# A change to a kernel

A Trainium2 kernel in raw Bass for eight cores. Each change is traced through the code before it is run; then its result is given, and at the end why.

## The inputs

From the reference program:

~~~python
kernel_name = 'mk_flamingo_gated_d1_seqx_r4_1bb2ea'
~~~

The reference program's inputs, by name, type and shape, before any split over the cores:

~~~text
x: float32 [4, 512, 256]
ctx_1024: float32 [4, 1601, 256]
g_xattn: float32 [1]
g_ffn: float32 [1]
L0_xattn_wq: float32 [256, 256]
L0_xattn_bq: float32 [256]
L0_xattn_wk: float32 [256, 256]
L0_xattn_bk: float32 [256]
L0_xattn_wv: float32 [256, 256]
L0_xattn_bv: float32 [256]
L0_xattn_wo: float32 [256, 256]
L0_xattn_bo: float32 [256]
L0_ffn_Wr: float32 [256, 8]
L0_ffn_br: float32 [8]
L0_ffn_W1: float32 [8, 256, 1024]
L0_ffn_b1: float32 [8, 1024]
L0_ffn_W2: float32 [8, 1024, 256]
L0_ffn_b2: float32 [8, 256]
~~~

## The kernel

This version passes the check below. Parts that the changes do not touch are left out, as marked.

~~~python
import concourse.bass as bass
from concourse import mybir
from contextlib import ExitStack
fp32 = mybir.dt.float32
f32r = mybir.dt.float32r
bf16 = mybir.dt.bfloat16
ALU = mybir.AluOpType
ACT = mybir.ActivationFunctionType
AX = mybir.AxisListType
NCORES = 8
H = 16
def flamingo_rows(nc, x, ctxT, wq, wk, wv, wo, cols, rows, Wr, W1, W2, b2, out):
    D = b2.shape[1]
    E = b2.shape[0]
    DK = D // H
    KT = D // 128
    ST = x.shape[1] // D
    S = 128 * ST
    F = W1.shape[2] // KT
    FT = F // 128
    T = ctxT.shape[1] // KT
    EPS = 1e-5
    THRESH = 1e-9
    TW = T + T % 2
    NCH = 4
    CHUNK = [0] + [TW - (NCH - 1 - c) * (TW // NCH // 2 * 2) for c in range(NCH)]
    CW = max(CHUNK[c + 1] - CHUNK[c] for c in range(NCH))
    HALF_AT = CHUNK[NCH // 2]
    TP = 128
    TN = -(-T // TP)
    KPARTS = (0, 0, 1)
    QPARTS = (0, 1, 0)
    NB = len(KPARTS)
    SLOTS = 4
    HR_ = DK * SLOTS
    MAX_HI, MAX_LO = NB, SLOTS + NB
    HG = 2
    NG = H // HG
    GP = 128 // (HG * DK)
    STRIP = 32
    VC = DK + 1
    PAR = 128 // (HG * STRIP)
    STEPS = -(-TN // PAR)
    PR = 4
    BK, BQ, BV, B1 = 0, KT, 2 * KT, 3 * KT
    NCOLS = 3 * KT + E * FT
    BO, BR, GX, GF = 0, D, D + E, D + E + 1
    NROWS = D + E + 2
    def tile_rows(n):
        return min(TP, T - n * TP)
    def step_tiles(step):
        return range(PAR * step, min(PAR * step + PAR, TN))
    def chunk(c):
        return slice(CHUNK[c], CHUNK[c + 1])
    def width(c):
        return CHUNK[c + 1] - CHUNK[c]
    def real_width(c):
        return min(CHUNK[c + 1], T) - CHUNK[c]
    with ExitStack() as es:
        def buf(stack, name, shape, dt=fp32):
            return stack.enter_context(nc.sbuf_tensor(name, shape, dt))
        sems = {}
        def S_(name):
            if name not in sems:
                sems[name] = es.enter_context(nc.semaphore(name))
            return sems[name]
        psum = es.enter_context(nc.psum_tensor("psum", [128, 8 * 512], fp32))
        bank = [psum[:, 512 * i:512 * i + 512] for i in range(8)]
        slot = [psum[:, 0:1024], psum[:, 1024:2048]]
        pv_acc = bank[7]
        fold = buf(es, "fold", [128, HG * STRIP])
        ident_r = buf(es, "ident_r", [128, 128], f32r)
        warm_bf = buf(es, "warm_bf", [128, 128], bf16)
        cols_c = buf(es, "cols_c", [128, NCOLS + 128])
        ident = cols_c[:, NCOLS:NCOLS + 128]
# ... lines 76 to 90 left out
        wr_lo = buf(es, "wr_lo", [128, KT, E], f32r)
        b2_sb = buf(es, "b2_sb", [E, D])
        v_sb = buf(es, "v_sb", [128, TN, H, VC])
        o_sb = buf(es, "o_sb", [128, S])
        a_st = buf(es, "a_st", [128, ST, D])
        aT_hi = buf(es, "aT_hi", [128, KT, S], f32r)
        aT_lo = buf(es, "aT_lo", [128, KT, S], f32r)
        mx2 = buf(es, "mx2", [128, 2, ST, HG, NCH])
        mx = buf(es, "mx", [128, ST, HG])
        mpad = buf(es, "mpad", [128, ST, HG, HR_], f32r)
        rec = buf(es, "rec", [128, ST, HG])
        xs, zz, z2, gate, mean, tau_k, root, size_r, half_c = [
            buf(es, n, [128, ST, E]) for n in ("xs", "zz", "z2", "gate", "mean", "tau_k", "root", "size_r", "half_c")]
        ranked = buf(es, "ranked", [128, ST, E])
        powers, sums, carry = [buf(es, n, [128, 2, ST, E]) for n in ("powers", "sums", "carry")]
        br_half = buf(es, "br_half", [128, E])
        tau, total = [buf(es, n, [128, ST, 1]) for n in ("tau", "total")]
        gT = buf(es, "gT", [E, S])
        early = ExitStack()
        ctx_raw = buf(early, "ctx_raw", [128, KT * TW])
        cT_hi = buf(early, "cT_hi", [128, KT, TW], f32r)
# ... lines 112 to 126 left out
        NKEEP = 1
        HR = 4
        att = ExitStack()
        k_st = buf(att, "k_st", [128, NG, TW], f32r)
        q_st = buf(att, "q_st", [128, NG, S], f32r)
        prob = [buf(att, f"prob{i}", [128, PAR, HG, S]) for i in range(PR)]
        att.close()
        w1.append([buf(es, "w1_hi1", [128, KT, F], f32r), buf(es, "w1_lo1", [128, KT, F], f32r)])
        w2.append([buf(es, "w2_hi1", [128, FT, D], f32r), buf(es, "w2_lo1", [128, FT, D], f32r)])
# ... lines 136 to 139 left out
        JOBS = [("x",), ("k", 0, 0), ("k", 1, 0), ("q",), ("k", 0, 1), ("v", 0), ("v", 1), ("k", 0, 2), ("k", 0, 3),
                ("k", 1, 1), ("k", 1, 2), ("k", 1, 3), ("v", 2), ("v", 3), ("v", 4), ("v", 5), ("v", 6)]
        NJ = len(JOBS)
        RING = 4
        job_at = {job: i for i, job in enumerate(JOBS)}
        LOWS = [job for job in JOBS if job[0] != "v"]
        low_at = {job: i for i, job in enumerate(LOWS)}
        def wait_low(eng, job):
            eng.wait_ge(S_("low_made"), low_at[job] + 1)
        def stack_k(eng, g, first, end, done):
            m, hp = divmod(g, GP)
            eng.wait_ge(S_("rows_set"), g + 2)
            for j in range(NB):
                eng.dma_start(k_st[j:128:SLOTS, g, CHUNK[first]:CHUNK[end]].bitcast(fp32),
                              kp[KPARTS[j]][hp:128:GP, m, CHUNK[first]:CHUNK[end]].bitcast(fp32))\
                   .then_inc(S_(done), 16)
        def stack_q(eng, m):
            eng.wait_ge(S_("rows_set"), 1)
            for j in range(NB):
                eng.dma_start(q_st[j:128:SLOTS, GP * m:GP * m + GP, :].bitcast(fp32),
                              qp[QPARTS[j]][:, m, :].bitcast(fp32))\
                   .then_inc(S_(f"q_in{m}"), 16)
        def wait_k(eng, g, c):
            eng.wait_ge(S_(f"k_in0_{c}" if g == 0 else f"k_in{g}"), 16 * NB)
        def wait_q(eng, m):
            eng.wait_ge(S_(f"q_in{m}"), 16 * NB)
        def ring_bank(job):
            return bank[4 + job_at[job] % RING]
        UNITS = ST * NCH
        LEAD, TURN_AFTER = 4, 2
        def units(g, first, end):
            order = [(st, c) for c in range(NCH) for st in range(ST)]
            return [("unit", g, *u, i) for i, u in enumerate(order)][first:end] if g < NG else []
        def with_turn(g, more):
            return more + units(g + 1, 0, TURN_AFTER) + [("turn", g)] + units(g + 1, TURN_AFTER, LEAD)
        PRO = with_turn(0, units(0, 0, UNITS))
        ITEM_PLAN = ((1, 1), (0, 1), (0, 0), (1, 0), (1, 1), (1, 0), (1, 1))
        NORM_AT, TURNED_AT = 2, 5
        GK = NG // KT
        def group_items(g):
            queue = with_turn(g + 1, units(g + 1, LEAD, UNITS)) if g + 1 < NG else []
            steps = []
            for first, second in ITEM_PLAN:
                steps.append((queue[:first], queue[first:first + second]))
                queue = queue[first + second:]
            assert not queue
            if g:
                steps[NORM_AT][0].insert(0, ("output", g - 1))
                if g % GK == 0:
                    steps[TURNED_AT][1].append(("attn", g // GK - 1))
            return steps
        ITEMS = [group_items(g) for g in range(NG)]
        THROUGH = PRO + [item for steps in ITEMS for first, second in steps for item in first + second] \
            + [("output", NG - 1), ("attn", KT - 1)]
        pos_of = {item: i for i, item in enumerate(THROUGH)}
        LAST_OUTPUT = pos_of["output", NG - 1]
        def slot_of(item):
            return slot[0] if pos_of[item] >= LAST_OUTPUT else slot[pos_of[item] % 2]
        def score_bank(gs, h):
            return bank[4 + (HG * gs + h) % 3]
        def slot_needs(item):
            p = pos_of[item]
            return p if p >= LAST_OUTPUT else p - 1
        def raw_chunk(c):
            return ctx_raw[:, KT * CHUNK[c]:KT * CHUNK[c + 1]].rearrange("p (k t) -> p k t", k=KT)
        def ctx_lo(eng, c):
            eng.wait_ge(S_(f"c_hi{c}"), 1)
            eng.tensor_tensor(cT_lo[:, :, chunk(c)], raw_chunk(c), cT_hi[:, :, chunk(c)].bitcast(fp32),
                              ALU.subtract).then_inc(S_(f"c_lo{c}"), 1)
        SPLIT_STEPS = 2
        def split_maxima(eng):
            return [
                lambda: eng.tensor_copy(mpad[:, :, :, MAX_HI], mx[:, :, :]),
                lambda: eng.tensor_tensor(mpad[:, :, :, MAX_LO], mx[:, :, :], mpad[:, :, :, MAX_HI].bitcast(fp32),
                                          ALU.subtract)]
        LAG_V = 1
        PV_AFTER = [[gs - LAG_V] if gs >= LAG_V else [] for gs in range(NG * STEPS)]
        PIECES = 8
        LO_PIECES = 4
        W_FIRST = 2
        LO_FIRST = NG - LO_PIECES
        NH = E * FT
        LAG = 3
        WARM_START, WARM_KEYS, WARM_TURN, WARM_NORM, WARM_SPLIT = 80, 6, 7, 32, 4
        ROUTE_AT = 5
        GATE_STEPS = 22
        ROOT_STEP = 11
        GATES_AT = 18
        ADD_AT = {max(GATES_AT + 5 + e, 0 if e < NKEEP else (e + 1) * FT + LAG + 1): e for e in range(E - 1)}
        def expert_out(e, i):
            return bank[(3, 1)[i]][:, 0:D] if e == E - 1 else bank[2 + e % 2][:, D * i:D * i + D]
        def hi_piece(e, q):
            dst = (w1 if q < PIECES // 2 else w2)[e % 2][0]
            src = (w1_raw if q < PIECES // 2 else w2_raw)[e % 2]
            n = KT * F // (PIECES // 2)
            o = q % (PIECES // 2) * n
            return [t.rearrange("p a b -> p (a b)")[:, o:o + n] for t in (dst, src)]
        def lo_part(e, q):
            dst, raw = hi_piece(e, q)
            n = KT * F // (PIECES // 2)
            o = q % (PIECES // 2) * n
            lo = (w1 if q < PIECES // 2 else w2)[e % 2][1].rearrange("p a b -> p (a b)")[:, o:o + n]
            return lo, raw, dst
        def wait_lo(eng, e, second):
            if e == 0:
                eng.wait_ge(S_("we_lo_first"), LO_PIECES if second else LO_PIECES // 2)
            else:
                eng.wait_ge(S_("we_lo"), (e - 1) * PIECES + (PIECES if second else PIECES // 2))
        def lo_piece(e, q):
            i = 0 if q < LO_PIECES // 2 else 1
            n = KT * F // (LO_PIECES // 2)
            o = q % (LO_PIECES // 2) * n
            return [t.rearrange("p a b -> p (a b)")[:, o:o + n]
                    for t in ((w1, w2)[i][e % 2][1], (w1_raw, w2_raw)[i][e % 2], (w1, w2)[i][e % 2][0])]
        with nc.Block() as block:
            @block.sync
            def _(eng):
                def load_chunk(c):
                    eng.dma_start(raw_chunk(c)[:, :, 0:real_width(c)],
                                  ctxT[:, KT * CHUNK[c]:KT * (CHUNK[c] + real_width(c))]
                                  .rearrange("p (k t) -> p k t", k=KT)).then_inc(S_(f"ctx_in{c}"), 16)
                def load_w(n, w):
                    eng.dma_start(w_raw[n][:, :, :].rearrange("p k n -> p (k n)"), w)\
                       .then_inc(S_(f"w{n}_in"), 16)
# ... lines 264 to 285 left out
                def first_k(c, parts):
                    for j in parts:
                        eng.dma_start(k_st[j:128:SLOTS, 0, chunk(c)].bitcast(fp32),
                                      kp[KPARTS[j]][0:128:GP, 0, chunk(c)].bitcast(fp32))\
                           .then_inc(S_(f"k_in0_{c}"), 16)
                def first_k_hi(c):
                    eng.wait_ge(S_("proj_read"), job_at["k", 0, c] + 1)
                    first_k(c, [j for j in range(NB) if KPARTS[j] == 0])
                def first_k_lo(c):
                    wait_low(eng, ("k", 0, c))
                    first_k(c, [j for j in range(NB) if KPARTS[j] == 1])
# ... lines 297 to 324 left out
            def _(eng):
# ... lines 326 to 335 left out
                def set_rows(g):
                    eng.memset(k_st[:, g, :].bitcast(fp32), -1.0).then_inc(S_("rows_set"), 1)
# ... lines 338 to 340 left out
                def inverse_deviation(n):
                    eng.wait_ge(S_("var_made"), n + 1)
                    eng.tensor_tensor(rstd[:, :], vpe[:, :], neg_half[:, :], ALU.pow).then_inc(S_("rstd_made"), 1)
                def weight_lo(n):
                    eng.wait_ge(S_(f"w{n}_hi"), 1)
                    eng.tensor_tensor(w_lo[n][:, :, :], w_raw[n][:, :, :], w_hi[n][:, :, :].bitcast(fp32),
                                      ALU.subtract).then_inc(S_(f"w{n}_split"), 1)
                inverse_deviation(0)
                weight_lo("v")
                ctx_lo(eng, 3)
                set_rows(1)
                eng.wait_ge(S_("cols_in"), 16)
                eng.tensor_copy(ident_r[:, :], ident[:, :]).then_inc(S_("ident_made"), 1)
                eng.tensor_tensor(fold[:, :], ident[:, 0:HG * STRIP], ident[:, HG * STRIP:128], ALU.add)\
                   .then_inc(S_("ident_made"), 1)
                for g in range(2, NG):
                    set_rows(g)
                weight_lo("o")
                def expert_lo(e, q):
                    dst, raw, hi = lo_piece(e, q)
                    eng.wait_ge(S_("we_hi"), e * PIECES + (q + 1) * PIECES // LO_PIECES)
                    eng.tensor_tensor(dst, raw, hi.bitcast(fp32), ALU.subtract).then_inc(S_("we_lo_first"), 1)
                for g in range(1, NG):
                    eng.wait_ge(S_("mx_made"), g + 1)
# ... lines 365 to 374 left out
            def _(eng):
                def weight_hi(n):
                    eng.wait_ge(S_(f"w{n}_in"), 16)
                    eng.activation(w_hi[n][:, :, :], w_raw[n][:, :, :], ACT.Copy).then_inc(S_(f"w{n}_hi"), 1)
                def ctx_hi(c):
                    eng.wait_ge(S_(f"ctx_in{c}"), 16)
                    eng.activation(cT_hi[:, :, chunk(c)], raw_chunk(c), ACT.Copy).then_inc(S_(f"c_hi{c}"), 1)
# ... lines 382 to 424 left out
                eng.activation(tg[:, :], rows_b[:, GX:GX + 2], ACT.Tanh).then_inc(S_("tanh_made"), 1)
                eng.activation(wr_hi[:, :, :], wr_raw[:, :, :], ACT.Copy).then_inc(S_("wr_hi"), 1)
                for n in range(2, 7):
                    evacuate(("v", n))
                def expert_hi(e, q):
                    dst, raw = hi_piece(e, q)
                    eng.wait_ge(S_(f"w{1 if q < PIECES // 2 else 2}_in{e % 2}"), (e // 2 + 1) * 16)
                    if e >= 2:
                        eng.wait_ge(S_("h_made" if q < PIECES // 2 else "y_made"), (e - 1) * FT)
                    eng.activation(dst, raw, ACT.Copy).then_inc(S_("we_hi"), 1)
                def copy_output(g):
                    eng.wait_ge(S_("pv_step"), (g + 1) * STEPS)
                    if g:
                        eng.wait_ge(S_("slot_made"), pos_of["output", g - 1] + 1)
                    eng.activation(o_sb[:, :], pv_acc[:, 0:S], ACT.Copy).then_inc(S_("o_copied"), 1)
                def attn_hi(k):
                    eng.wait_ge(S_("slot_made"), pos_of["attn", k] + 1)
                    eng.activation(aT_hi[:, k, :], slot_of(("attn", k))[:, 0:S], ACT.Identity,
                                   bias=cols_c[:, BV + k:BV + k + 1]).then_inc(S_("attn_hi"), 1)
                piece = 0
                for g in range(NG):
                    for step in range(STEPS):
                        gs = g * STEPS + step
                        eng.wait_ge(S_("scores_made"), gs + 1)
                        tiles = step_tiles(step)
                        r = tile_rows(tiles[0])
                        for h in range(HG):
                            eng.activation(prob[gs % PR][0:r, 0:len(tiles), h, :],
                                           score_bank(gs, h)[0:r, 0:S * len(tiles)]
                                           .rearrange("p (n s) -> p n s", s=S), ACT.Exp, scale=float(DK) ** -0.5)\
                               .then_inc(S_("exp_made"), 1)
                        for item in ITEMS[g][step][1]:
                            if item[0] == "attn":
                                attn_hi(item[1])
                        if g and step == LAG_V - 1:
                            copy_output(g - 1)
                        if g >= W_FIRST and step % 2 == 0 and piece < PIECES:
                            expert_hi(0, piece)
                            piece += 1
                copy_output(NG - 1)
                attn_hi(KT - 1)
                for k in range(KT):
                    eng.wait_ge(S_("y_turned"), k + 1)
                    eng.activation(xT_hi[:, k, :], bank[k][:, 0:S], ACT.Copy).then_inc(S_("y_hi"), 1)
                def keep(e):
                    eng.wait_ge(S_("y_made"), (e + 1) * FT)
                    eng.activation(y_keep[e][:, :, :].rearrange("p i d -> p (i d)"), bank[2 + e % 2], ACT.Copy)\
                       .then_inc(S_("y_kept"), 1)
# ... lines 473 to 489 left out
            def _(eng):
# ... lines 491 to 500 left out
                def normalise(n):
                    eng.wait_ge(S_("rstd_made"), n + 1)
                    for i in range(ST):
                        eng.tensor_scalar(xn[:, i, :], x_sb[:, i, :], mv[:, i, 0:1], rstd[:, i:i + 1],
                                          ALU.subtract, ALU.mult).then_inc(S_("xn_made"), 1)
# ... lines 506 to 523 left out
                def ctx_hi(c):
                    eng.wait_ge(S_(f"ctx_in{c}"), 16)
                    if c == NCH - 1:
                        eng.wait_ge(S_("pad_made"), 1)
                    eng.tensor_copy(cT_hi[:, :, chunk(c)], raw_chunk(c)).then_inc(S_(f"c_hi{c}"), 1)
# ... lines 529 to 547 left out
                def prepare_routes():
                    eng.wait_ge(S_("tanh_made"), 1)
                    eng.wait_ge(S_("wr_hi"), 1)
                    eng.tensor_tensor(wr_lo[:, :, :], wr_raw[:, :, :], wr_hi[:, :, :].bitcast(fp32), ALU.subtract)\
                       .then_inc(S_("wr_split"), 1)
                    eng.tensor_scalar(br_half[:, :], rows_b[:, BR:BR + E], 0.5, None, ALU.mult)\
                       .then_inc(S_("br_halved"), 1)
                def maximum(g, st, c, u):
                    item = ("unit", g, st, c, u)
                    eng.wait_ge(S_("slot_made"), pos_of[item] + 1)
                    if u == 0 and g >= 2:
                        eng.wait_ge(S_("mx_made"), g - 1)
                    eng.tensor_reduce(mx2[:, g % 2, st, :, c],
                                      slot_of(item).rearrange("p (h t) -> p h t", h=HG)[:, :, 0:real_width(c)],
                                      AX.X, ALU.max).then_inc(S_("slot_read"), 1)
                    if u == UNITS - 1:
                        eng.wait_ge(S_("slot_read"), pos_of[item] + 1)
                        if g > 1:
                            eng.wait_ge(S_("late_m_step"), (g - 1) * SPLIT_STEPS)
                        eng.tensor_reduce(mx[:, :, :], mx2[:, g % 2, :, :, :], AX.X, ALU.max).then_inc(S_("mx_made"), 1)
                    if g == 0 and u == UNITS - 1:
                        eng.wait_ge(S_("mx_made"), 1)
                        eng.wait_ge(S_("mpad_zero"), 1)
                        for i, step in enumerate(split_maxima(eng)):
                            step().then_inc(S_("m_step"), 1)
                            if i + 1 < SPLIT_STEPS:
                                eng.wait_ge(S_("m_step"), i + 1)
                def maxima_in(g):
                    item = ("turn", g)
                    eng.wait_ge(S_("slot_made"), pos_of[item] + 1)
                    eng.tensor_tensor(q_st[:, g, :], slot_of(item)[:, 0:S], q_st[:, g, :].bitcast(fp32), ALU.add)\
                       .then_inc(S_("slot_read"), 1)
                    if g == 0:
                        prepare_routes()
                def divide(g):
                    item = ("output", g)
                    eng.wait_ge(S_("slot_made"), pos_of[item] + 1)
                    turned = slot_of(item)[:, 0:ST * HG * STRIP].rearrange("p (i h c) -> p i h c", i=ST, h=HG)
                    eng.reciprocal(rec[:, :, :], turned[:, :, :, DK]).then_inc(S_("rec_made"), 1)
                    eng.wait_ge(S_("rec_made"), g + 1)
                    eng.tensor_tensor(
                        a_st[:, :, g * HG * DK:(g + 1) * HG * DK].rearrange("p i (h c) -> p i h c", h=HG),
                        turned[:, :, :, 0:DK],
                        rec[:, :, :].rearrange("p i (h a) -> p i h a", a=1).broadcast_to([128, ST, HG, DK]),
                        ALU.mult).then_inc(S_("slot_read"), 1)
                def attn_lo(k):
                    item = ("attn", k)
                    eng.wait_ge(S_("attn_hi"), k + 1)
                    eng.scalar_tensor_tensor(aT_lo[:, k, :], slot_of(item)[:, 0:S], cols_c[:, BV + k:BV + k + 1],
                                             aT_hi[:, k, :].bitcast(fp32), ALU.add, ALU.subtract)\
                       .then_inc(S_("slot_read"), 1)
                def maximum_at(g, u):
                    maximum(*units(g, u, u + 1)[0][1:])
                maximum_at(0, 0)
# ... lines 602 to 615 left out
                maxima_in(0)
                for u in range(TURN_AFTER, LEAD):
                    maximum_at(1, u)
                READ = dict(unit=maximum, turn=maxima_in, output=divide, attn=attn_lo)
                for kind, *more in THROUGH[len(PRO):]:
                    if (kind, *more) == ("output", NG - 1):
                        eng.scalar_tensor_tensor(
                            xn[:, :, :], rows_b[:, BO:BO + D].rearrange("p (a d) -> p a d", a=1)
                            .broadcast_to([128, ST, D]), tg[:, 0:1], x_sb[:, :, :], ALU.mult, ALU.add)\
# ... lines 625 to 638 left out
                def expert_lo(e, q):
                    dst, raw, hi = lo_part(e, q)
                    eng.wait_ge(S_("we_hi"), e * PIECES + q + 1)
                    eng.tensor_tensor(dst, raw, hi.bitcast(fp32), ALU.subtract).then_inc(S_("we_lo"), 1)
# ... lines 643 to 744 left out
                def gates_on(j):
                    if j >= ROUTE_AT:
                        next(gates_in_steps, None)
                def copy_gates():
                    eng.wait_ge(S_("gates_turned"), 1)
                    eng.tensor_copy(gT[:, :], bank[1][0:E, 0:S]).then_inc(S_("gT_made"), 1)
                def bias_rows():
                    eng.wait_ge(S_("bias_made"), 1)
                    eng.tensor_tensor(x_sb[:, :, :].rearrange("p i d -> p (i d)"),
                                      x_sb[:, :, :].rearrange("p i d -> p (i d)"), bank[0], ALU.add)\
                       .then_inc(S_("x_added"), ST)
                def add_expert(e, i, src):
                    eng.wait_ge(S_("x_added"), ST * e + i + 1)
                    op = eng.scalar_tensor_tensor(x_sb[:, i, :], src, gate[:, i, e:e + 1], x_sb[:, i, :],
                                                  ALU.mult, ALU.add)
                    op.then_inc(S_("x_added"), 1)
                def add_kept(e):
                    eng.wait_ge(S_("y_kept"), e + 1)
                    for i in range(ST):
                        add_expert(e, i, y_keep[e][:, i, :])
                def add_rows(e):
                    eng.wait_ge(S_("y_made"), (e + 1) * FT)
                    for i in range(ST):
                        add_expert(e, i, expert_out(e, i))
# ... lines 769 to 787 left out
            def _(eng):
                def stay_warm(n, dst, rows):
                    for _ in range(n):
                        last = eng.matmul(dst[:, 0:rows.shape[1]], rows[:, 0:128], rows, start=True, stop=True)
                    return last
                def three(out_ap, lhs, rhs, clear=True):
                    n = 0
                    for k in range(KT):
                        for a, c in ((0, 0), (0, 1), (1, 0)):
                            op = eng.matmul(out_ap, lhs(a, k), rhs(c, k), start=(n == 0 and clear),
                                            stop=(n == 3 * KT - 1), skip_group_check=True)
                            n += 1
                    return op
# ... lines 801 to 840 left out
                def wait_slot(item):
                    if slot_needs(item) > 0:
                        eng.wait_ge(S_("slot_read"), slot_needs(item))
                def max_unit(g, st, c, u):
                    item = ("unit", g, st, c, u)
                    if u == 0:
                        wait_q(eng, g // GP)
                    if u == 0 or g == 0 and st == 0:
                        wait_k(eng, g, c)
                    wait_slot(item)
                    for h in range(HG):
                        rows = slice(HR_ * h, HR_ * h + HR_)
                        last = eng.matmul(slot_of(item)[:, 512 * h:512 * h + width(c)],
                                          q_st[rows, g, 128 * st:128 * st + 128], k_st[rows, g, chunk(c)],
                                          start=True, stop=True)
                    last.then_inc(S_("slot_made"), 1)
                def turn_max(g):
                    item = ("turn", g)
                    eng.wait_ge(S_("ident_made"), 2)
                    if g == 0:
                        eng.wait_ge(S_("m_step"), SPLIT_STEPS)
                    else:
                        eng.wait_ge(S_("late_m_step"), g * SPLIT_STEPS)
                    wait_slot(item)
                    for i in range(ST):
                        last = eng.matmul(slot_of(item)[:, 128 * i:128 * i + 128],
                                          mpad[:, i, :, :].rearrange("p h r -> p (h r)"), ident_r[:, :],
                                          start=True, stop=True)
                    last.then_inc(S_("slot_made"), 1)
                def turn_output(g):
                    item = ("output", g)
                    eng.wait_ge(S_("o_copied"), g + 1)
                    wait_slot(item)
                    w = HG * STRIP
                    for i in range(ST):
                        last = eng.matmul(slot_of(item)[:, w * i:w * i + w], o_sb[:, 128 * i:128 * i + 128],
                                          fold[:, :], start=True, stop=True)
                    last.then_inc(S_("slot_made"), 1)
                def turn_attn(k):
                    item = ("attn", k)
                    eng.wait_ge(S_("slot_read"), pos_of["output", GK * k + GK - 1] + 1)
                    wait_slot(item)
                    for i in range(ST):
                        last = eng.transpose(slot_of(item)[:, 128 * i:128 * i + 128],
                                             a_st[:, i, 128 * k:128 * k + 128], ident[:, :])
                    last.then_inc(S_("slot_made"), 1)
                MAKE = dict(unit=max_unit, turn=turn_max, output=turn_output, attn=turn_attn)
                eng.wait_ge(S_("warm_set"), 1)
                stay_warm(WARM_START, bank[0], warm_bf[:, :])
                def unit_at(g, u):
                    max_unit(*units(g, u, u + 1)[0][1:])
# ... lines 892 to 938 left out
                def scores(gs):
                    g, step = divmod(gs, STEPS)
                    if gs:
                        eng.wait_ge(S_("exp_made"), HG * gs - 1)
                    for t, n in enumerate(step_tiles(step)):
                        for h in range(HG):
                            rows = slice(HR_ * h, HR_ * h + HR_)
                            last = eng.matmul(score_bank(gs, h)[0:tile_rows(n), S * t:S * t + S],
                                              k_st[rows, g, n * TP:n * TP + tile_rows(n)], q_st[rows, g, :],
                                              start=(t == 0), stop=True, skip_group_check=True)
                    last.then_inc(S_("scores_made"), 1)
                def weigh_v(gs):
                    g, step = divmod(gs, STEPS)
                    if step == 0 and g:
                        eng.wait_ge(S_("o_copied"), g)
                    eng.wait_ge(S_("exp_made"), HG * (gs + 1))
                    for n in step_tiles(step):
                        for h in range(HG):
                            o = STRIP * (HG * (n % PAR) + h)
                            last = eng.matmul(pv_acc[o:o + VC, 0:S], v_sb[0:tile_rows(n), n, g * HG + h, :],
                                              prob[gs % PR][0:tile_rows(n), n % PAR, h, :],
                                              start=(n < PAR), stop=(n >= TN - PAR))
                    last.then_inc(S_("pv_step"), 1)
                def out_project(k):
                    eng.wait_ge(S_("attn_hi"), k + 1)
                    for a, c in ((0, 0), (0, 1), (1, 0)):
                        if a == 1:
                            eng.wait_ge(S_("slot_read"), pos_of["attn", k] + 1)
                        for i in range(ST):
                            last = eng.matmul(bank[2][:, D * i:D * i + D],
                                              (aT_hi, aT_lo)[a][:, k, 128 * i:128 * i + 128],
                                              (wo_hi, wo_lo)[c][:, k, :],
                                              start=(k == 0 and i == 0 and (a, c) == (0, 0)),
                                              stop=(k == KT - 1 and a == 1), skip_group_check=True)
                    return last
                eng.wait_ge(S_("proj_read"), NJ)
                for gs in range(NG * STEPS):
                    g, step = divmod(gs, STEPS)
                    if step == 0:
                        eng.wait_ge(S_("slot_read"), pos_of["turn", g] + 1)
                    scores(gs)
                    for item in ITEMS[g][step][0]:
                        MAKE[item[0]](*item[1:])
                    for done in PV_AFTER[gs]:
                        weigh_v(done)
                    for item in ITEMS[g][step][1]:
                        MAKE[item[0]](*item[1:])
                eng.wait_ge(S_("slot_read"), LAST_OUTPUT)
                eng.wait_ge(S_("wo_split"), 1)
                for gs in range(sum(PV_AFTER, [])[-1] + 1, NG * STEPS):
                    weigh_v(gs)
                warm_rows = wo_hi[:, 0, :]
                turn_output(NG - 1)
                for k in range(KT - 1):
                    out_project(k)
                turn_attn(KT - 1)
                stay_warm(WARM_TURN, bank[3], warm_rows)
                out_project(KT - 1).then_inc(S_("o_projected"), 1)
                stay_warm(WARM_NORM, bank[3], warm_rows)
# ... lines 998 to 1038 left out
                def route():
                    eng.wait_ge(S_("wr_split"), 1)
                    three(bank[0][0:E, 0:S], lambda a, k: (wr_hi, wr_lo)[a][:, k, :],
                          lambda a, k: (xT_hi, xT_lo)[a][:, k, :]).then_inc(S_("routed"), 1)
                def turn_logits():
                    eng.wait_ge(S_("logits_copied"), 1)
                    for i in range(ST):
                        last = eng.transpose(bank[1][:, E * i:E * i + E], gT[:, 128 * i:128 * i + 128],
                                             ident[0:E, 0:E])
                    last.then_inc(S_("logits_turned"), 1)
                def turn_gates():
                    eng.wait_ge(S_("gate_step"), GATE_STEPS)
                    for i in range(ST):
                        last = eng.transpose(bank[1][0:E, 128 * i:128 * i + 128], gate[:, i, :], ident[:, :])
                    last.then_inc(S_("gates_turned"), 1)
                def gated_bias():
                    eng.wait_ge(S_("gT_made"), 1)
                    for i in range(ST):
                        last = eng.matmul(bank[0][:, D * i:D * i + D], gT[:, 128 * i:128 * i + 128], b2_sb[:, :],
                                          start=(i == 0), stop=True, skip_group_check=True)
                    last.then_inc(S_("bias_made"), 1)
# ... lines 1060 to 1073 left out
def kernel(**inputs):
# ... lines 1075 to 1079 left out
    B, S, D = x.shape
    E, F = a["L0_ffn_b1"].shape
    DK = D // H
    PAIRS = 128 // DK // 2
    per_batch = NCORES // B
    rows_of = S // per_batch
    def across_heads(w):
        lead = w.shape[:-1]
        return np.moveaxis(w.reshape(*lead, D // 128, PAIRS, 2, DK), -3, -1).reshape(*lead, D)
    def by_partition(w):
        lead, (rows, n) = w.shape[:-2], w.shape[-2:]
        return np.moveaxis(w.reshape(*lead, rows // 128, 128, n), -3, -2).reshape(*lead, 128, rows // 128 * n)
    def by_chunk(c):
        n = c.shape[1]
        w = (n + n % 2) // 4 // 2 * 2
        first = n + n % 2 - 3 * w
        edges = [0, first, first + w, first + 2 * w, n]
        return np.concatenate([by_partition(c[:, i:j]) for i, j in zip(edges, edges[1:])], axis=1)
    def columns(v):
        return v.reshape(-1, 128).T
# ... lines 1100 to 1111 left out
    for core in range(NCORES):
# ... lines 1113 to 1117 left out
    args = {name[3:]: nc.dram_tensor(name, value.shape, mybir.dt.from_np(value.dtype), kind="ExternalInput").ap()
            for name, value in maps[0].items()}
    out = nc.dram_tensor("out", (rows_of, D), fp32, kind="ExternalOutput").ap()
# ... lines 1121 to 1125 left out
~~~

## The check

Each version is built for the chip and then run in the instruction-level simulator with its race detector on. The run must end, and the outputs must be finite and agree with the reference within bounds. A version can fail by a data race, a semaphore race, a deadlock, NaN or inf, wrong values, a read of memory that it has not written, or a refusal by the build. The simulator fills memory that was never written with NaN and refuses most reads of bytes that still belong to an earlier tile. The race detector takes semaphore waits and drains, with what follows from them, as order. Queue order serves between TensorE's matmuls and transposes, except in the row-tile case below; on another engine it does not order a compute instruction's write after an earlier compute instruction's read, whatever the distance. It also counts as data races, when nothing orders them, two engines on one PSUM bank and 32-partition quadrant, reads included; two matmuls from different row tiles of one tiling mode into one bank and quadrant; and two Pool instructions in which different Q7 cores both read or both write the same 16 partitions, the cores being counted from each operand's start partition. A wait on an engine's compute instruction covers its earlier compute instructions. Most reads of SBUF or PSUM bytes last written under another tensor's name are refused, padding included.

## Change 1, to the kernel above

~~~diff
--- before.py
+++ after.py
@@ -68,7 +68,8 @@
         bank = [psum[:, 512 * i:512 * i + 512] for i in range(8)]
         slot = [psum[:, 0:1024], psum[:, 1024:2048]]
         pv_acc = bank[7]
-        fold = buf(es, "fold", [128, HG * STRIP])
+        fold_v = buf(es, "fold_v", [128, HG, DK])
+        fold_sum = buf(es, "fold_sum", [128, HG, DK])
         ident_r = buf(es, "ident_r", [128, 128], f32r)
         warm_bf = buf(es, "warm_bf", [128, 128], bf16)
         cols_c = buf(es, "cols_c", [128, NCOLS + 128])
@@ -91,21 +92,20 @@
         wr_lo = buf(es, "wr_lo", [128, KT, E], f32r)
         b2_sb = buf(es, "b2_sb", [E, D])
         v_sb = buf(es, "v_sb", [128, TN, H, VC])
-        o_sb = buf(es, "o_sb", [128, S])
-        a_st = buf(es, "a_st", [128, ST, D])
         aT_hi = buf(es, "aT_hi", [128, KT, S], f32r)
         aT_lo = buf(es, "aT_lo", [128, KT, S], f32r)
         mx2 = buf(es, "mx2", [128, 2, ST, HG, NCH])
         mx = buf(es, "mx", [128, ST, HG])
         mpad = buf(es, "mpad", [128, ST, HG, HR_], f32r)
-        rec = buf(es, "rec", [128, ST, HG])
+        rec = buf(es, "rec", [128, S])
+        divided = buf(es, "divided", [128, S])
         xs, zz, z2, gate, mean, tau_k, root, size_r, half_c = [
             buf(es, n, [128, ST, E]) for n in ("xs", "zz", "z2", "gate", "mean", "tau_k", "root", "size_r", "half_c")]
         ranked = buf(es, "ranked", [128, ST, E])
         powers, sums, carry = [buf(es, n, [128, 2, ST, E]) for n in ("powers", "sums", "carry")]
         br_half = buf(es, "br_half", [128, E])
         tau, total = [buf(es, n, [128, ST, 1]) for n in ("tau", "total")]
-        gT = buf(es, "gT", [E, S])
+        gT = rec[0:E, :]
         early = ExitStack()
         ctx_raw = buf(early, "ctx_raw", [128, KT * TW])
         cT_hi = buf(early, "cT_hi", [128, KT, TW], f32r)
@@ -129,6 +129,8 @@
         att = ExitStack()
         k_st = buf(att, "k_st", [128, NG, TW], f32r)
         q_st = buf(att, "q_st", [128, NG, S], f32r)
+        NO = NG - 1
+        o_sb = buf(att, "o_sb", [128, NO, S])
         prob = [buf(att, f"prob{i}", [128, PAR, HG, S]) for i in range(PR)]
         att.close()
         w1.append([buf(es, "w1_hi1", [128, KT, F], f32r), buf(es, "w1_lo1", [128, KT, F], f32r)])
@@ -173,33 +175,45 @@
         def with_turn(g, more):
             return more + units(g + 1, 0, TURN_AFTER) + [("turn", g)] + units(g + 1, TURN_AFTER, LEAD)
         PRO = with_turn(0, units(0, 0, UNITS))
-        ITEM_PLAN = ((1, 1), (0, 1), (0, 0), (1, 0), (1, 1), (1, 0), (1, 1))
-        NORM_AT, TURNED_AT = 2, 5
+        ITEM_PLAN = ((1, 0), (1, 0), (1, 1), (0, 1), (1, 0), (1, 1), (1, 0))
+        FOLD_AT = (1, 3)
+        QUARTER = S // GP
         GK = NG // KT
         def group_items(g):
-            queue = with_turn(g + 1, units(g + 1, LEAD, UNITS)) if g + 1 < NG else []
+            queue = units(g + 1, LEAD, UNITS) + (units(g + 2, 0, TURN_AFTER) or [None] * TURN_AFTER) \
+                + [("turn", g + 1)] + units(g + 2, TURN_AFTER, LEAD) if g + 1 < NG else []
             steps = []
             for first, second in ITEM_PLAN:
-                steps.append((queue[:first], queue[first:first + second]))
-                queue = queue[first + second:]
+                here, queue = queue[:first + second], queue[first + second:]
+                steps.append(([item for item in here[:first] if item], [item for item in here[first:] if item]))
             assert not queue
-            if g:
-                steps[NORM_AT][0].insert(0, ("output", g - 1))
-                if g % GK == 0:
-                    steps[TURNED_AT][1].append(("attn", g // GK - 1))
+            if g == NG - 1:
+                for k in range(KT):
+                    steps[FOLD_AT[k]][0].append(("fold", k))
             return steps
         ITEMS = [group_items(g) for g in range(NG)]
         THROUGH = PRO + [item for steps in ITEMS for first, second in steps for item in first + second] \
-            + [("output", NG - 1), ("attn", KT - 1)]
+            + [("last", NG - 1)]
         pos_of = {item: i for i, item in enumerate(THROUGH)}
-        LAST_OUTPUT = pos_of["output", NG - 1]
+        LAST_FOLD = pos_of["last", NG - 1]
+        def folded(k):
+            return range(GK * k, min(GK * k + GK, NG - 1))
+        FIRST_FOLD = pos_of["fold", 0]
         def slot_of(item):
-            return slot[0] if pos_of[item] >= LAST_OUTPUT else slot[pos_of[item] % 2]
+            return slot[pos_of[item] % 2]
+        def slot_needs(item):
+            return pos_of[item] - 1
+        def sums_and_values(item, w):
+            sums, values = (1, 0) if item[0] == "last" else ((0, 1), (2, 0))[item[1]]
+            return bank[sums][:, 0:w], bank[values][:, 0:w]
+        LAST_BANKS = [4 + (HG * (NG - 1) * STEPS + i) % 3 for i in range(3)]
+        LAST_BANKS.insert(1, 3)
         def score_bank(gs, h):
+            if gs >= (NG - 1) * STEPS:
+                return bank[LAST_BANKS[(HG * (gs - (NG - 1) * STEPS) + h) % 4]]
             return bank[4 + (HG * gs + h) % 3]
-        def slot_needs(item):
-            p = pos_of[item]
-            return p if p >= LAST_OUTPUT else p - 1
+        def exps_before(gs):
+            return HG * (gs - 1) if gs > (NG - 1) * STEPS else HG * gs - 1
         def raw_chunk(c):
             return ctx_raw[:, KT * CHUNK[c]:KT * CHUNK[c + 1]].rearrange("p (k t) -> p k t", k=KT)
         def ctx_lo(eng, c):
@@ -216,11 +230,11 @@
         PV_AFTER = [[gs - LAG_V] if gs >= LAG_V else [] for gs in range(NG * STEPS)]
         PIECES = 8
         LO_PIECES = 4
-        W_FIRST = 2
+        W_FIRST, W_STEPS = 2, (2, 5)
         LO_FIRST = NG - LO_PIECES
         NH = E * FT
         LAG = 3
-        WARM_START, WARM_KEYS, WARM_TURN, WARM_NORM, WARM_SPLIT = 80, 6, 7, 32, 4
+        WARM_START, WARM_KEYS, WARM_COPY, WARM_TURN, WARM_NORM, WARM_SPLIT = 80, 6, 2, 8, 32, 4
         ROUTE_AT = 5
         GATE_STEPS = 22
         ROOT_STEP = 11
@@ -351,7 +365,12 @@
                 set_rows(1)
                 eng.wait_ge(S_("cols_in"), 16)
                 eng.tensor_copy(ident_r[:, :], ident[:, :]).then_inc(S_("ident_made"), 1)
-                eng.tensor_tensor(fold[:, :], ident[:, 0:HG * STRIP], ident[:, HG * STRIP:128], ALU.add)\
+                of_tile = [ident[:, HG * STRIP * n:HG * STRIP * (n + 1)].rearrange("p (h c) -> p h c", h=HG)
+                           for n in range(PAR)]
+                eng.tensor_tensor(fold_v[:, :, :], of_tile[0][:, :, 0:DK], of_tile[1][:, :, 0:DK], ALU.add)\
+                   .then_inc(S_("ident_made"), 1)
+                eng.tensor_tensor(fold_sum[:, :, :], of_tile[0][:, :, DK:VC].broadcast_to([128, HG, DK]),
+                                  of_tile[1][:, :, DK:VC].broadcast_to([128, HG, DK]), ALU.add)\
                    .then_inc(S_("ident_made"), 1)
                 for g in range(2, NG):
                     set_rows(g)
@@ -434,13 +453,9 @@
                     eng.activation(dst, raw, ACT.Copy).then_inc(S_("we_hi"), 1)
                 def copy_output(g):
                     eng.wait_ge(S_("pv_step"), (g + 1) * STEPS)
-                    if g:
-                        eng.wait_ge(S_("slot_made"), pos_of["output", g - 1] + 1)
-                    eng.activation(o_sb[:, :], pv_acc[:, 0:S], ACT.Copy).then_inc(S_("o_copied"), 1)
-                def attn_hi(k):
-                    eng.wait_ge(S_("slot_made"), pos_of["attn", k] + 1)
-                    eng.activation(aT_hi[:, k, :], slot_of(("attn", k))[:, 0:S], ACT.Identity,
-                                   bias=cols_c[:, BV + k:BV + k + 1]).then_inc(S_("attn_hi"), 1)
+                    if g >= NO:
+                        eng.wait_ge(S_("slot_made"), pos_of["fold", (g - NO) // GK] + 1)
+                    eng.activation(o_sb[:, g % NO, :], pv_acc[:, 0:S], ACT.Copy).then_inc(S_("o_copied"), 1)
                 piece = 0
                 for g in range(NG):
                     for step in range(STEPS):
@@ -453,16 +468,12 @@
                                            score_bank(gs, h)[0:r, 0:S * len(tiles)]
                                            .rearrange("p (n s) -> p n s", s=S), ACT.Exp, scale=float(DK) ** -0.5)\
                                .then_inc(S_("exp_made"), 1)
-                        for item in ITEMS[g][step][1]:
-                            if item[0] == "attn":
-                                attn_hi(item[1])
                         if g and step == LAG_V - 1:
                             copy_output(g - 1)
-                        if g >= W_FIRST and step % 2 == 0 and piece < PIECES:
+                        if g >= W_FIRST and step in W_STEPS and piece < PIECES:
                             expert_hi(0, piece)
                             piece += 1
                 copy_output(NG - 1)
-                attn_hi(KT - 1)
                 for k in range(KT):
                     eng.wait_ge(S_("y_turned"), k + 1)
                     eng.activation(xT_hi[:, k, :], bank[k][:, 0:S], ACT.Copy).then_inc(S_("y_hi"), 1)
@@ -579,23 +590,45 @@
                        .then_inc(S_("slot_read"), 1)
                     if g == 0:
                         prepare_routes()
-                def divide(g):
-                    item = ("output", g)
+                def parts_of_attn(k, rows):
+                    eng.tensor_scalar(aT_hi[rows, k, :], divided[rows, :], cols_c[rows, BV + k:BV + k + 1], None, ALU.add)\
+                       .then_inc(S_("attn_hi"), 1)
+                def low_of_attn(k, rows):
+                    eng.scalar_tensor_tensor(aT_lo[rows, k, :], divided[rows, :], cols_c[rows, BV + k:BV + k + 1],
+                                             aT_hi[rows, k, :].bitcast(fp32), ALU.add, ALU.subtract)\
+                       .then_inc(S_("slot_read"), 1)
+                def divide(k):
+                    item = ("fold", k)
+                    rows = slice(0, HG * DK * len(folded(k)))
+                    eng.wait_ge(S_("sums_made"), k + 1)
+                    sums, values = sums_and_values(item, S)
+                    eng.reciprocal(rec[rows, :], sums[rows, :]).then_inc(S_("rec_made"), 1)
+                    eng.wait_ge(S_("rec_made"), k + 1)
                     eng.wait_ge(S_("slot_made"), pos_of[item] + 1)
-                    turned = slot_of(item)[:, 0:ST * HG * STRIP].rearrange("p (i h c) -> p i h c", i=ST, h=HG)
-                    eng.reciprocal(rec[:, :, :], turned[:, :, :, DK]).then_inc(S_("rec_made"), 1)
-                    eng.wait_ge(S_("rec_made"), g + 1)
-                    eng.tensor_tensor(
-                        a_st[:, :, g * HG * DK:(g + 1) * HG * DK].rearrange("p i (h c) -> p i h c", h=HG),
-                        turned[:, :, :, 0:DK],
-                        rec[:, :, :].rearrange("p i (h a) -> p i h a", a=1).broadcast_to([128, ST, HG, DK]),
-                        ALU.mult).then_inc(S_("slot_read"), 1)
-                def attn_lo(k):
-                    item = ("attn", k)
+                    eng.tensor_tensor(divided[rows, :], values[rows, :], rec[rows, :], ALU.mult)\
+                       .then_inc(S_("o_divided"), 1)
+                    eng.wait_ge(S_("o_divided"), k + 1)
+                    parts_of_attn(k, rows)
                     eng.wait_ge(S_("attn_hi"), k + 1)
-                    eng.scalar_tensor_tensor(aT_lo[:, k, :], slot_of(item)[:, 0:S], cols_c[:, BV + k:BV + k + 1],
-                                             aT_hi[:, k, :].bitcast(fp32), ALU.add, ALU.subtract)\
-                       .then_inc(S_("slot_read"), 1)
+                    low_of_attn(k, rows)
+                def divide_last(g):
+                    item = ("last", g)
+                    w = HG * DK
+                    rows = slice(w * (g % GK), w * (g % GK) + w)
+                    eng.wait_ge(S_("sums_made"), KT + 1)
+                    sums, values = sums_and_values(item, QUARTER)
+                    eng.reciprocal(rec[:, 0:QUARTER], sums).then_inc(S_("rec_made"), 1)
+                    eng.wait_ge(S_("rec_made"), KT + 1)
+                    eng.wait_ge(S_("slot_made"), pos_of[item] + 1)
+                    for n in range(GP):
+                        of = slice(w * n, w * n + w)
+                        eng.tensor_tensor(divided[rows, QUARTER * n:QUARTER * n + QUARTER],
+                                          values[of, :], rec[of, 0:QUARTER], ALU.mult)\
+                           .then_inc(S_("o_divided"), 1)
+                    eng.wait_ge(S_("o_divided"), KT + GP)
+                    parts_of_attn(KT - 1, rows)
+                    eng.wait_ge(S_("attn_hi"), KT + 1)
+                    low_of_attn(KT - 1, rows)
                 def maximum_at(g, u):
                     maximum(*units(g, u, u + 1)[0][1:])
                 maximum_at(0, 0)
@@ -616,9 +649,9 @@
                 maxima_in(0)
                 for u in range(TURN_AFTER, LEAD):
                     maximum_at(1, u)
-                READ = dict(unit=maximum, turn=maxima_in, output=divide, attn=attn_lo)
+                READ = dict(unit=maximum, turn=maxima_in, fold=divide, last=divide_last)
                 for kind, *more in THROUGH[len(PRO):]:
-                    if (kind, *more) == ("output", NG - 1):
+                    if (kind, *more) == ("last", NG - 1):
                         eng.scalar_tensor_tensor(
                             xn[:, :, :], rows_b[:, BO:BO + D].rearrange("p (a d) -> p a d", a=1)
                             .broadcast_to([128, ST, D]), tg[:, 0:1], x_sb[:, :, :], ALU.mult, ALU.add)\
@@ -856,7 +889,7 @@
                     last.then_inc(S_("slot_made"), 1)
                 def turn_max(g):
                     item = ("turn", g)
-                    eng.wait_ge(S_("ident_made"), 2)
+                    eng.wait_ge(S_("ident_made"), 3)
                     if g == 0:
                         eng.wait_ge(S_("m_step"), SPLIT_STEPS)
                     else:
@@ -867,24 +900,34 @@
                                           mpad[:, i, :, :].rearrange("p h r -> p (h r)"), ident_r[:, :],
                                           start=True, stop=True)
                     last.then_inc(S_("slot_made"), 1)
-                def turn_output(g):
-                    item = ("output", g)
+                def fold_output(k):
+                    item = ("fold", k)
+                    sums, values = sums_and_values(item, S)
+                    eng.wait_ge(S_("slot_read"), FIRST_FOLD)
+                    if k:
+                        eng.wait_ge(S_("rec_made"), k)
+                    for dst, fold, done in ((sums, fold_sum, S_("sums_made")), (values, fold_v, S_("slot_made"))):
+                        for n, g in enumerate(folded(k)):
+                            eng.wait_ge(S_("o_copied"), g + 1)
+                            w = HG * DK
+                            last = eng.matmul(dst[w * n:w * n + w, :],
+                                              fold[:, :, :].rearrange("p h c -> p (h c)"), o_sb[:, g % NO, :],
+                                              start=True, stop=True, skip_group_check=True)
+                        last.then_inc(done, 1)
+                def fold_last(g):
+                    item = ("last", g)
+                    sums, values = sums_and_values(item, QUARTER)
+                    eng.wait_ge(S_("slot_read"), LAST_FOLD)
                     eng.wait_ge(S_("o_copied"), g + 1)
-                    wait_slot(item)
-                    w = HG * STRIP
-                    for i in range(ST):
-                        last = eng.matmul(slot_of(item)[:, w * i:w * i + w], o_sb[:, 128 * i:128 * i + 128],
-                                          fold[:, :], start=True, stop=True)
-                    last.then_inc(S_("slot_made"), 1)
-                def turn_attn(k):
-                    item = ("attn", k)
-                    eng.wait_ge(S_("slot_read"), pos_of["output", GK * k + GK - 1] + 1)
-                    wait_slot(item)
-                    for i in range(ST):
-                        last = eng.transpose(slot_of(item)[:, 128 * i:128 * i + 128],
-                                             a_st[:, i, 128 * k:128 * k + 128], ident[:, :])
-                    last.then_inc(S_("slot_made"), 1)
-                MAKE = dict(unit=max_unit, turn=turn_max, output=turn_output, attn=turn_attn)
+                    for dst, fold, done in ((sums, fold_sum, S_("sums_made")), (values, fold_v, S_("slot_made"))):
+                        for n in range(GP):
+                            w = HG * DK
+                            last = eng.matmul(dst[w * n:w * n + w, :],
+                                              fold[:, :, :].rearrange("p h c -> p (h c)"),
+                                              o_sb[:, g % NO, QUARTER * n:QUARTER * n + QUARTER],
+                                              start=True, stop=True, skip_group_check=True)
+                        last.then_inc(done, 1)
+                MAKE = dict(unit=max_unit, turn=turn_max, fold=fold_output)
                 eng.wait_ge(S_("warm_set"), 1)
                 stay_warm(WARM_START, bank[0], warm_bf[:, :])
                 def unit_at(g, u):
@@ -939,7 +982,7 @@
                 def scores(gs):
                     g, step = divmod(gs, STEPS)
                     if gs:
-                        eng.wait_ge(S_("exp_made"), HG * gs - 1)
+                        eng.wait_ge(S_("exp_made"), exps_before(gs))
                     for t, n in enumerate(step_tiles(step)):
                         for h in range(HG):
                             rows = slice(HR_ * h, HR_ * h + HR_)
@@ -960,10 +1003,11 @@
                                               start=(n < PAR), stop=(n >= TN - PAR))
                     last.then_inc(S_("pv_step"), 1)
                 def out_project(k):
-                    eng.wait_ge(S_("attn_hi"), k + 1)
+                    whole = k < KT - 1
+                    eng.wait_ge(S_("attn_hi"), k + 1 if whole else KT + 1)
                     for a, c in ((0, 0), (0, 1), (1, 0)):
                         if a == 1:
-                            eng.wait_ge(S_("slot_read"), pos_of["attn", k] + 1)
+                            eng.wait_ge(S_("slot_read"), pos_of["fold", k] + 1 if whole else LAST_FOLD + 1)
                         for i in range(ST):
                             last = eng.matmul(bank[2][:, D * i:D * i + D],
                                               (aT_hi, aT_lo)[a][:, k, 128 * i:128 * i + 128],
@@ -983,15 +1027,14 @@
                         weigh_v(done)
                     for item in ITEMS[g][step][1]:
                         MAKE[item[0]](*item[1:])
-                eng.wait_ge(S_("slot_read"), LAST_OUTPUT)
                 eng.wait_ge(S_("wo_split"), 1)
                 for gs in range(sum(PV_AFTER, [])[-1] + 1, NG * STEPS):
                     weigh_v(gs)
                 warm_rows = wo_hi[:, 0, :]
-                turn_output(NG - 1)
+                stay_warm(WARM_COPY, bank[3], warm_rows)
+                fold_last(NG - 1)
                 for k in range(KT - 1):
                     out_project(k)
-                turn_attn(KT - 1)
                 stay_warm(WARM_TURN, bank[3], warm_rows)
                 out_project(KT - 1).then_inc(S_("o_projected"), 1)
                 stay_warm(WARM_NORM, bank[3], warm_rows)
~~~

### Trace

1. Hunks in order.
- `fold` becomes `fold_v` and `fold_sum`, each [128, HG, DK].
- `o_sb` moves to `att` as [128, 7, S]. `a_st` goes. `rec` becomes [128, S], `divided` is new, and `gT` aliases `rec[0:E, :]`.
- The item plan loses "output" and "attn", and gains "fold" and "last". Slots, folding banks, last-group score banks and `exps_before` change.
- `W_STEPS` and warm counts change.
- `ident_made` reaches 3.
- ACT: `copy_output` indexes `o_sb`; `attn_hi` goes.
- DVE: `divide`, `divide_last` and two helpers; new semaphores `sums_made`, `o_divided`.
- PE: `fold_output`, `fold_last`, new waits in `scores` and `out_project`, and a removed `slot_read` wait.

2. Constants. `mpad` rows `h r` must fill 128, so 2·DK·4 = 128 and DK = 16, D = 256, KT = 2. `x_sb` against `bank[0]` gives ST = 2, S = 256. So NG = 8, GP = 4, GK = 4, PAR = 2, UNITS = 8, and the seven-entry plan gives STEPS = 7. QUARTER = 64.

3. Does the plan empty its queue? For g = 0..5 it is 4 + 2 + 1 + 2 = 9, and ITEM_PLAN sums to 9. For g = 6 it is 4 units, two `None`, then `turn 7`: 7 entries, with the turn in step 5. For g = 7 only folds remain, in steps 1 and 3. PRO has 13 items. Positions: 13 + 54 = 67, `turn 7` is 71, fold 0 is 72, fold 1 is 73, last is 74. Among units and turns the order equals the old one, so `mx2`, `mx` and `mpad` handoffs keep their sequence. PE runs firsts then seconds per step, matching THROUGH.

4. Fold arithmetic. `fold_v[p,(h,c)]` sums identity columns 32h+c and 64+32h+c. As stationary operand it yields [32, S] with row 16h+c. `fold_sum` broadcasts column 32h+16, the sum row, over 16. Group g lands at partitions 32·(g%4), feature 128k + 32n + 16h + c, which is where the old `a_st` transpose put it. Output starts are 0/32/64/96 with K = 128, so column tiles are legal and the quadrants distinct. Each is its own start/stop. Operands are fp32 on both sides.

5. Are the folds built before PE reads them? Pool increments `ident_made` three times, and `turn_max` waits 3 before any fold. The Pool operands all start at partition 0.

6. `o_sb` reuse. NO = 7. `copy_output(0..6)` fill distinct slots. `copy_output(7)` rewrites slot 0 after `slot_made` ≥ 73, the last matmul of fold 0, which covers its sums matmuls too. `fold_output(1)` waits `o_copied` up to 7. `copy_output(6)` needs `pv_step` 49, from `weigh_v(48)`, issued at gs = 49, before step 3. No cycle. Unused `pv_acc` rows are copied whole as before; who last filled them is in the left-out projections, but the same copy and the same zero weights met them earlier.

7. Banks of the folds. Fold 0: sums 0, values 2. Both wait `slot_read` ≥ 72, so every unit and turn is read. Fold 1: sums 1, values 0; bank 0's earlier reader is the fold 0 reciprocal, closed by `eng.wait_ge(S_("rec_made"), k)`. Last: sums 1, values 0, behind `slot_read` ≥ 74. While DVE reads sums, PE writes values in another bank. `out_project` overwrites bank 2, whose reader finished before `slot_read` 74.

8. Score banks. 98 % 3 = 2, so the list is [6, 4, 5] and with 3 inserted [6, 3, 4, 5]. gs = 48 used 4, 5. gs = 49 uses 6, 3: bank 6 was read by exp 96 (gs 47, h 1), and the wait is 97. Bank 3 was a slot bank; `slot_read` ≥ 72 before the scores frees it. gs = 50 uses 4, 5: needs 98, and 2·49 = 98. gs = 51 uses 6, 3: needs 100, waits 100. gs = 55 uses 6, 3 again, needs 108, waits 108. The row tiles differ for the two h in different banks, and any reuse passes through ACT. Then `stay_warm(WARM_COPY, bank[3], …)`: is bank 3 still being read? `weigh_v(55)` waits `exp_made` 112, which includes that read. The removed `slot_read` wait is not needed here.

9. DVE ordering in `divide`. A write of `divided` in fold 1 follows the read in `low_of_attn(0)`, and queue order alone does not serve. `rec_made` ≥ 2 is waited first; that reciprocal is later on DVE than `low_of_attn(0)`, and the wait covers earlier instructions. The same holds with `rec_made` ≥ 3 in `divide_last`. Reciprocal overwriting `rec`: its last read was closed by the `o_divided` wait. Counts: `o_divided` 1, 2, then 6 = KT + GP; `attn_hi` 1, 2, 3; `sums_made` 1, 2, 3. Each has one incrementing engine, and each item adds one `slot_read`.

10. Operand rules. Each `tensor_tensor` takes one PSUM input; the Trainium skill's PSUM page allows only one. In `divide_last` both inputs start at 32n and the output at 96. The Vector pages restrict two SBUF inputs in different quadrants; here only `rec` is SBUF, and a differing output quadrant merely makes an instruction held. The three SBUF inputs of `low_of_attn` all start at 0 or all at 96. `tensor_scalar` has the shape already used for `br_half`.

11. Coverage. Fold 1 fills rows 0:96 (groups 4, 5, 6), and reads 0:96. The last fills four quadrants × 64 columns and writes `divided[96:128]` in four column blocks, complete. `aT_hi[:, 1]` is whole when `attn_hi` is 3, and `aT_lo` when `slot_read` is 75, which are the waits in `out_project(1)`.

12. `gT` over `rec`: same tensor name, so no name refusal. The gate writes come after `o_projected`, which follows PE's wait on the DVE reads of `rec`. Its own writer of logits is left out (`gate_steps` and neighbours), but must follow `routed`.

13. `W_STEPS`: two pieces per group, g = 2..5, eight in all. `expert_lo` needs `we_hi` 2, 4, 6, 8. With LO_FIRST = 4 this would come at g = 4..7; the calling lines are left out, though ACT needs only groups 2..5, whose turns precede.

14. Space and overlay. The `es` part shrinks by 2 KiB and `att` grows by 7 KiB; the total cannot be formed. Bytes of `o_sb` might be reused after `att.close()`. The printed ACT order puts `y_turned` waits, which follow `fold_last`, before later expert work; the loads (`load_expert`) are left out.

15. Weighing. No printed line yields a fault. The riskiest new access is the `divided` rewrite after `low_of_attn`, closed by the `rec_made` wait; next is bank 3 as a score bank, closed by `slot_read` ≥ 72 and `exp_made` 112. What remains uncertain is the unseen overlay and space. The forecast is a pass.

Verdict before the run: it passes the check (chance of passing: 80 in 100).

### Result

The version passed the check.

## Why change 1 passed

A near version failed with a data race:

~~~text
PsumBankConflict: PSUM bank conflict (core 0): DVE READ(psum) and the earlier PE WRITE(psum) both use PSUM bank 0, partitions 0-31, and nothing orders them: the earlier instruction is PE instruction #749 and engine DVE is only synchronized with PE instructions through #748.
Prior Instruction I-2746 :  PE Matmult wait:S[o_copied]>=1 out=[dt.float32@psum_set+256:[[4096, 32], [1, 256]]] in=[dt.float32@o_sb_set:[[1792, 128], [1, 256]], dt.float32@fold_v_set:[[32, 128], [1, 32]]] start_tensor_calc=True stop_tensor_calc=True tile_size=(128, 32) tile_position=(0, 0) 
[cut]
~~~

From that version to this one:

~~~diff
--- before.py
+++ after.py
@@ -205,6 +205,6 @@
             return pos_of[item] - 1
         def sums_and_values(item, w):
-            own = bank[item[1]] if item[0] == "fold" else bank[0]
-            return own[:, 0:w], own[:, 256:256 + w]
+            sums, values = (1, 0) if item[0] == "last" else ((0, 1), (2, 0))[item[1]]
+            return bank[sums][:, 0:w], bank[values][:, 0:w]
         LAST_BANKS = [4 + (HG * (NG - 1) * STEPS + i) % 3 for i in range(3)]
         LAST_BANKS.insert(1, 3)
@@ -905,4 +905,6 @@
                     sums, values = sums_and_values(item, S)
                     eng.wait_ge(S_("slot_read"), FIRST_FOLD)
+                    if k:
+                        eng.wait_ge(S_("rec_made"), k)
                     for dst, fold, done in ((sums, fold_sum, S_("sums_made")), (values, fold_v, S_("slot_made"))):
                         for n, g in enumerate(folded(k)):
@@ -916,5 +918,5 @@
                     item = ("last", g)
                     sums, values = sums_and_values(item, QUARTER)
-                    eng.wait_ge(S_("slot_read"), FIRST_FOLD + 1)
+                    eng.wait_ge(S_("slot_read"), LAST_FOLD)
                     eng.wait_ge(S_("o_copied"), g + 1)
                     for dst, fold, done in ((sums, fold_sum, S_("sums_made")), (values, fold_v, S_("slot_made"))):
~~~

The easiest place to break is the early start of `eng.reciprocal(rec[rows, :], sums[rows, :])`. It waits only for `sums_made`, which PE raises after the `fold_sum` matmuls, while PE goes straight on to the `fold_v` matmuls. PSUM is guarded by bank and 32-partition quadrant, not by address: the check's text counts such pairs, reads included, and the Trainium skill's PSUM page reports collisions even at disjoint columns.

`sums_and_values` keeps this right: indexed by the fold, `((0, 1), (2, 0))` gives fold 0 banks 0 and 1 and fold 1 banks 2 and 0 (sums first), and the last fold uses banks 1 and 0.

The near version put both halves in one bank, at columns 0 and 256. Its message shows that: PE #749 writes `psum_set+256` with `fold_v_set` after `o_copied` ≥ 1, in bank 0, partitions 0-31, while DVE is synchronized only through #748. The DVE read is likely fold 0's reciprocal; the message does not name it.

The split makes bank 0 pass from fold 0's sums to fold 1's values, closed by `eng.wait_ge(S_("rec_made"), k)`. The last fold takes over bank 1 from fold 0's values and bank 0 from fold 1's values, both closed by `slot_read` ≥ `LAST_FOLD`, 74. Dropping either wait alone: not run.

On a chip. No chip run of this version is shown, and a pass in the simulator leaves that open.

The trace in hindsight. The forecast was right. Step 7 decided it: "While DVE reads sums, PE writes values in another bank", with the waits for `rec_made` and for `slot_read` 74. Two of its bank numbers are false: it read `((0, 1), (2, 0))` as sums and values per fold, giving 0/2 and 1/0, but the index picks the pair, so fold 0 has sums 0 and values 1, and fold 1 has sums 2 and values 0. The last fold's 1/0 is right. Its conclusion stands, since each pair is still two different banks and the same waits close the hand-overs. The recount gives positions 72, 73 and 74, last-group banks [6, 3, 4, 5], waits 97, 98, 100 and 108, and `o_divided` 1, 2, 6.

Steps 6, 12, 13 and 14 rested partly on left-out lines: the unused `pv_acc` rows, the writer of the logits into `gT`, the `expert_lo` calls, and the overlay on `o_sb` with the space total. The result settles those for this check in the simulator only.

To carry over. When a reader's wait is split so that it starts on half of a PSUM result, check that the half still being written lies in another bank or another 32-partition quadrant, then check each bank's hand-over to the next fold.
